# Start-up path: reciprocal standard deviation of the first two chunks moved to ScalarE and VectorE, and split waits for the early projection matmuls

A Trainium2 kernel in raw Bass for eight cores, reviewed for correctness before it was run.

## The reference

~~~python
import numpy as np
import jax
import jax.numpy as jnp
def _softmax(x, axis=-1):
    return jax.nn.softmax(x, axis=axis)
def _gelu(x):
    return jax.nn.gelu(x, approximate=True)
def _silu(x):
    return jax.nn.silu(x)
def _sigmoid(x):
    return jax.nn.sigmoid(x)
def _layernorm(x, axis=-1, eps=1e-5):
    m = jnp.mean(x, axis=axis, keepdims=True)
    v = jnp.var(x, axis=axis, keepdims=True)
    return (x - m) / jnp.sqrt(v + eps)
def _scatter_add(tgt, idx, src, axis=0):
    return tgt.at[idx].add(src)
def _segment_sum(src, seg, n):
    return jax.ops.segment_sum(src, seg, n)
kernel_name = 'mk_recurrent_d1_jaxref_1024_83c431'
def setup_inputs(seed: int = 0):
    np.random.seed(seed)
    _w = jnp.asarray
    def _L0_attn_setup():
        import jax, jax.numpy as jnp
        import numpy as np
        D_MODEL = 1024
        NHEAD = 16
        HEAD_DIM = D_MODEL // NHEAD
        WINDOW = 128
        BATCH = 2
        SEQ = 4096
        def _sliding_window_attention(q, k, v, window):
            B, H, S, D = q.shape
            W = window
            nc = S // W
            qc = q.reshape(B, H, nc, W, D)
            kb = k.reshape(B, H, nc, W, D)
            vb = v.reshape(B, H, nc, W, D)
            kprev = jnp.pad(kb, ((0, 0), (0, 0), (1, 0), (0, 0), (0, 0)))[:, :, :-1]
            vprev = jnp.pad(vb, ((0, 0), (0, 0), (1, 0), (0, 0), (0, 0)))[:, :, :-1]
            k2 = jnp.concatenate([kprev, kb], axis=3)
            v2 = jnp.concatenate([vprev, vb], axis=3)
            scores = jnp.einsum('bhcid,bhcjd->bhcij', qc, k2) / jnp.sqrt(jnp.asarray(D, dtype=q.dtype))
            i = jnp.arange(W)[:, None]
            j = jnp.arange(2 * W)[None, :]
            band = (j >= i + 1) & (j <= i + W)
            c = jnp.arange(nc)[:, None, None]
            valid = band[None] & ((c > 0) | (j[None] >= W))
            neg_inf = jnp.asarray(-jnp.inf, dtype=scores.dtype)
            scores = jnp.where(valid[None, None], scores, neg_inf)
            attn = jax.nn.softmax(scores, axis=-1)
            out = jnp.einsum('bhcij,bhcjd->bhcid', attn, v2)
            return out.reshape(B, H, S, D)
        key = jax.random.key(seed)
        kx, kq, kk, kv, ko = jax.random.split(key, 5)
        scale = 0.02
        return {'x': jax.random.normal(kx, (BATCH, SEQ, D_MODEL), dtype=jnp.float32), 'Wq': jax.random.normal(kq, (D_MODEL, D_MODEL), dtype=jnp.float32) * scale, 'Wk': jax.random.normal(kk, (D_MODEL, D_MODEL), dtype=jnp.float32) * scale, 'Wv': jax.random.normal(kv, (D_MODEL, D_MODEL), dtype=jnp.float32) * scale, 'Wo': jax.random.normal(ko, (D_MODEL, D_MODEL), dtype=jnp.float32) * scale}
    _L0_attn_in = _L0_attn_setup()
    def _L0_ffn_setup():
        import jax, jax.numpy as jnp
        import numpy as np
        INT8_MAX = 127.0
        def _absmax_scale(x, axes):
            amax = jnp.max(jnp.abs(x), axis=axes, keepdims=True)
            return jnp.maximum(amax, 1e-12) / INT8_MAX
        key = jax.random.key(seed)
        k1, k2 = jax.random.split(key)
        lhs = jax.random.normal(k1, (4, 8192, 1024), dtype=jnp.float32)
        rhs = jax.random.normal(k2, (1024, 1024), dtype=jnp.float32)
        return {'lhs': lhs, 'rhs': rhs}
    _L0_ffn_in = _L0_ffn_setup()
    _d = {
        "L0_attn_x": _L0_attn_in["x"],
        "L0_attn_Wq": _L0_attn_in["Wq"],
        "L0_attn_Wk": _L0_attn_in["Wk"],
        "L0_attn_Wv": _L0_attn_in["Wv"],
        "L0_attn_Wo": _L0_attn_in["Wo"],
        "L0_ffn_rhs": _L0_ffn_in["rhs"],
    }
    _x0 = _d["L0_attn_x"]
    _d["L0_attn_x"] = jax.random.normal(jax.random.fold_in(jax.random.key(seed), 1), (16, 2048, 1024), dtype=_x0.dtype)
    del _x0
    return _d
def reference(L0_attn_x, L0_attn_Wq, L0_attn_Wk, L0_attn_Wv, L0_attn_Wo, L0_ffn_rhs):
    def _L0_attn_ref(x, Wq, Wk, Wv, Wo):
        import jax, jax.numpy as jnp
        import numpy as np
        D_MODEL = 1024
        NHEAD = 16
        HEAD_DIM = D_MODEL // NHEAD
        WINDOW = 128
        BATCH = 2
        SEQ = 4096
        def _sliding_window_attention(q, k, v, window):
            B, H, S, D = q.shape
            W = window
            nc = S // W
            qc = q.reshape(B, H, nc, W, D)
            kb = k.reshape(B, H, nc, W, D)
            vb = v.reshape(B, H, nc, W, D)
            kprev = jnp.pad(kb, ((0, 0), (0, 0), (1, 0), (0, 0), (0, 0)))[:, :, :-1]
            vprev = jnp.pad(vb, ((0, 0), (0, 0), (1, 0), (0, 0), (0, 0)))[:, :, :-1]
            k2 = jnp.concatenate([kprev, kb], axis=3)
            v2 = jnp.concatenate([vprev, vb], axis=3)
            scores = jnp.einsum('bhcid,bhcjd->bhcij', qc, k2) / jnp.sqrt(jnp.asarray(D, dtype=q.dtype))
            i = jnp.arange(W)[:, None]
            j = jnp.arange(2 * W)[None, :]
            band = (j >= i + 1) & (j <= i + W)
            c = jnp.arange(nc)[:, None, None]
            valid = band[None] & ((c > 0) | (j[None] >= W))
            neg_inf = jnp.asarray(-jnp.inf, dtype=scores.dtype)
            scores = jnp.where(valid[None, None], scores, neg_inf)
            attn = jax.nn.softmax(scores, axis=-1)
            out = jnp.einsum('bhcij,bhcjd->bhcid', attn, v2)
            return out.reshape(B, H, S, D)
        B, S, E = x.shape
        q = (x @ Wq.T).reshape(B, S, NHEAD, HEAD_DIM).transpose(0, 2, 1, 3)
        k = (x @ Wk.T).reshape(B, S, NHEAD, HEAD_DIM).transpose(0, 2, 1, 3)
        v = (x @ Wv.T).reshape(B, S, NHEAD, HEAD_DIM).transpose(0, 2, 1, 3)
        attn_out = _sliding_window_attention(q, k, v, WINDOW)
        attn_out = attn_out.transpose(0, 2, 1, 3).reshape(B, S, E)
        return attn_out @ Wo.T
    def _L0_ffn_ref(lhs, rhs):
        import jax, jax.numpy as jnp
        import numpy as np
        INT8_MAX = 127.0
        def _absmax_scale(x, axes):
            amax = jnp.max(jnp.abs(x), axis=axes, keepdims=True)
            return jnp.maximum(amax, 1e-12) / INT8_MAX
        lhs_scale = _absmax_scale(lhs, (2,))
        rhs_scale = _absmax_scale(rhs, (0,))
        q_lhs = jnp.clip(jnp.round(lhs / lhs_scale), -INT8_MAX, INT8_MAX).astype(jnp.int8)
        q_rhs = jnp.clip(jnp.round(rhs / rhs_scale), -INT8_MAX, INT8_MAX).astype(jnp.int8)
        acc = jax.lax.dot_general(q_lhs, q_rhs, (((2,), (0,)), ((), ())), preferred_element_type=jnp.int32)
        return acc.astype(jnp.float32) * lhs_scale * rhs_scale
    x = L0_attn_x
    xn = _layernorm(x, axis=-1)
    s = _L0_attn_ref(xn, L0_attn_Wq, L0_attn_Wk, L0_attn_Wv, L0_attn_Wo)
    g = _silu(_L0_ffn_ref(xn, L0_ffn_rhs))
    x = x + s * g
    return x
~~~

## The kernel before

This version passed the check below.

~~~python
import numpy as np
import ml_dtypes
import concourse.bass as bass
import concourse.mybir as mybir
from concourse.bass_utils import run_bass_kernel_spmd
from contextlib import ExitStack
F32 = mybir.dt.float32
BF16 = mybir.dt.bfloat16
AF = mybir.ActivationFunctionType
ALU = mybir.AluOpType
AX = mybir.AxisListType
MAGIC = 12582912.0
NC = 32
NSEQ = 16
D = 1024
VW = 16 * 65
XS, XR, QLR, VR, NSM, LAG = 4, 3, 7, 6, 8, 2
MEAN, VAR, VE, Y0, YT, RSTD, AMAX, MX, LSH, REC, SQN, BNS = 0, 1, 2, 3, 4, 5, 6, 7, 8, 9, 10, 12
SMW = 24
C_MAGIC, C_NHALF, C_RST, C_RAM, C_RSC, C_RS, SMT = 192, 194, 196, 204, 212, 224, 240
NPRE, NTL = 6, 2
PE_MASK = (0, 1, 2)
class Tokens:
    def __init__(self, named=None):
        self.count = {}
        self.named = named if named is not None else {}
        self.emit = named is not None
    def add(self, sem, n, tag):
        c = self.count.get(sem, 0) + n
        self.count[sem] = c
        if tag is not None:
            self.named[(sem, tag)] = c
def halves(k, *idx):
    return [(k, i, h) for i in idx for h in range(2)]
def slot_gaps(c):
    s = c // 2
    x = [("KQ"[c % 2 == 0], s + 1, g) for g in range(4)]
    v, f, o = halves("V", c + 2), halves("F", c - LAG), halves("O", c - LAG)
    if c < 2:
        v4, v5 = halves("V", 4), halves("V", 5)
        return ([halves("TX", 4, 5), v4, halves("TR", 0) + v5[:1], v5[1:] + halves("TR", 1)],
                [halves("TR", 2), halves("TR", 3), halves("TR", 4) + [("RS", 0, 0)], halves("TR", 5)])[c]
    if c == 2:
        return [f[:1] + x[:1] + halves("TR", 6), x[1:2] + halves("TR", 7) + [("RS", 0, 1)], f[1:] + x[2:3], x[3:]]
    if c == 3:
        return [f[:1] + x[:1], f[1:] + x[1:2], x[2:3] + halves("O", 0), x[3:] + halves("O", 1)]
    if c >= NC - 2:
        return [f[:1], f[1:], o[:1], o[1:]]
    return [f[:1] + x[:1], f[1:] + x[1:3], x[3:] + v[:1] + o[:1], v[1:] + o[1:]]
def last_groups():
    return [g for k in "FO" for g in halves(k, *range(NC - LAG, NC))]
def pe_order():
    one = lambda gs: [("G", [g], range(8)) for g in gs]
    ks = lambda k, s: [(k, s, g) for g in range(4)]
    q0, q1, k0, k1 = ks("Q", 0), ks("Q", 1), ks("K", 0), ks("K", 1)
    v0, v1 = halves("V", 0, 1), halves("V", 2, 3)
    each = lambda gs, steps: [("G", [g], steps) for g in gs]
    out = one(halves("TX", 0, 1)) + [("G", q0, range(4))] + one(halves("TX", 2, 3))
    out += [("G", q1, range(4)), ("G", q0 + q1, range(4, 6))] + each(q0 + q1, range(6, 8))
    out += [("G", k0, range(4)), ("G", k1, range(4))] + each(k0 + k1, range(4, 8)) + one(halves("TL", 0, 1))
    out += [("G", v0, range(4)), ("G", v1, range(4)), ("G", v0 + v1, range(4, 6))] + each(v0 + v1, range(6, 8))
    out.insert(-2, ("S", 0, 0))
    for c in range(NC):
        for b, gap in enumerate(slot_gaps(c)):
            if c or b:
                out.append(("S", c, b))
                out.append(("A", c, b - 1) if b else ("A", c - 1, 3))
            out += one(gap)
    return out + [("A", NC - 1, 3)] + one(last_groups())
def evacuator(g):
    k, i, h = g
    if k == "TX" and i >= 4:
        return "a"
    if k == "TR":
        return "av"[h == 0 and i >= 6]
    if k in ("TX", "TL"):
        return "av"[h == 0]
    if k in ("Q", "K"):
        return "av"[i == 1]
    return "v" if k in "FO" else "a"
def build():
    nc = bass.Bass("TRN2", target_bir_lowering=False)
    dram = lambda n, shp, dt, k="ExternalInput": nc.dram_tensor(n, shp, dt, kind=k).ap()
    x_h = dram("x", [NC * 128, D], F32)
    w_hs = [dram(n, [D, D], F32) for n in ("wqt", "wkt", "wvt", "wot")]
    rhst_h = dram("rhst", [D, D], F32)
    mask_h = dram("mask", [128, 256], BF16)
    bias_h = dram("bias", [128, 256], BF16)
    ident_h = dram("ident", [128, 128], BF16)
    y_h = dram("y", [NC * 128, D], F32, "ExternalOutput")
    order = pe_order()
    groups = list(dict.fromkeys(g for o in order if o[0] == "G" for g in o[1]))
    wide = halves("TX", 2, 3) + halves("V", 0, 1) + halves("TL", 0, 1) + [(k, 1, g) for k in "QK" for g in range(4)]
    early = [g for g in groups if g in wide]
    bank, before = {}, {}
    for r, gs in enumerate(([g for g in groups if g not in early], early)):
        for i, g in enumerate(gs):
            bank[g] = 4 * r + i % 4
            if i >= 4:
                before[g] = gs[i - 4]
    with ExitStack() as es:
        sb = lambda n, cols, dt: es.enter_context(nc.sbuf_tensor(n, [128, cols], dt))
        wq, wk, wv, wo = [sb(n, 8192, BF16) for n in ("wq", "wk", "wv", "wo")]
        qrhs = sb("qrhs", 8192, BF16)
        xs = [sb(f"xs{i}", 1024, F32) for i in range(XS)]
        xr = [sb(f"xr{i}", 1024, F32) for i in range(XR)]
        xnr = [sb(f"xnr{i}", 1024, BF16) for i in range(2)]
        qlr = [sb(f"qlr{i}", 1024, BF16) for i in range(2)]
        xnt = [sb(f"xnt{i}", 2048, BF16) for i in range(2)]
        qlt = [sb(f"qlt{i}", 1024, BF16) for i in range(QLR)]
        qt = [sb(f"qt{i}", 2048, BF16) for i in range(2)]
        kt = [sb(f"kt{i}", 2048, BF16) for i in range(2)]
        vv = [sb(f"vv{i}", VW, BF16) for i in range(VR)]
        ee = [sb(f"ee{i}", 1024, BF16) for i in range(4)]
        ao = [sb(f"ao{i}", 1024, BF16) for i in range(2)]
        aot = [sb(f"aot{i}", 1024, BF16) for i in range(2)]
        zb, tb = sb("zz", 1024, F32), sb("tt", 1024, F32)
        zz, tt = [[t[:, h * 512:(h + 1) * 512] for h in range(2)] for t in (zb, tb)]
        gg = [sb(f"gg{i}", 1024, F32) for i in range(2)]
        rsb = sb("rsb", 1024, F32)
        mask = sb("mask_s", 256, BF16)
        bias = sb("bias_s", 256, BF16)
        ones = sb("ones_s", 128, F32)
        ident = sb("ident_s", 128, BF16)
        sm = sb("sm", SMT, F32)
        ps = lambda n, cols: es.enter_context(nc.psum_tensor(n, [128, cols], F32))
        pj = [ps(f"pj{i}", 512) for i in range(4)]
        psc = ps("psc", 1024)
        pav = [ps(f"pav{i}", 512) for i in range(2)]
        banks = [p[:] for p in pj + pav] + [psc[:, 0:512], psc[:, 512:1024]]
        names = ["t", "a", "v", "p", "lm", "li", "lb", "stl"]
        names += [f"w{w}{k}" for w in "qkvo" for k in range(8)]
        names += [f"lx{i}" for i in range(XS)] + [f"lr{i}" for i in range(XR)] + [f"st{i}" for i in range(XR)]
        names += [f"{n}{i}" for n in ("txn", "tql", "tao") for i in range(2)]
        names += [f"rh{i}" for i in range(8)]
        S = {n: es.enter_context(nc.semaphore("s_" + n)) for n in names}
        nc.const_aps.register(F32, MAGIC, sm[:, C_MAGIC:C_MAGIC + 1])
        block = es.enter_context(nc.Block())
        tok = [Tokens()]
        def op(fn, sem=None, tag=None, n=1):
            if tok[0].emit:
                i = fn()
                if sem is not None:
                    i.then_inc(S[sem], n)
            if sem is not None:
                tok[0].add(sem, n, tag)
        def need(eng, sem, tag):
            if tok[0].emit:
                eng.wait_ge(S[sem], tok[0].named[(sem, tag)])
        def landed(eng, sem, nth):
            if tok[0].emit:
                eng.wait_ge(S[sem], 16 * (nth + 1))
        def own(eng, sem):
            if tok[0].emit:
                eng.wait_ge(S[sem], tok[0].count[sem])
        def col(c, k, n=1):
            b = (c % NSM) * SMW + k
            return sm[:, b:b + n]
        def view(t, off, *dims):
            return bass.AP(t, off, [[t.shape[1], 128]] + [list(d) for d in dims])
        stage = [t[:] for t in gg + [zb, tb] + xr + gg[:1]]
        rst_bf = [aot[1][:], aot[0][:]] + [t[:, 0:512].bitcast(BF16) for t in stage[1:7]]
        def emptied(eng, g):
            need(eng, evacuator(g), ("ev",) + g)
        def load_x(sync, c):
            if c >= XS:
                need(sync, "v", ("ql", c - XS))
            op(lambda: sync.dma_start(xs[c % XS][:], x_h[c * 128:(c + 1) * 128, :]), f"lx{c % XS}", c, 16)
        def load_xr(sync, c):
            if c >= XR:
                landed(sync, f"st{c % XR}", c // XR - 1)
            else:
                need(sync, "t", ("TR", 7, 1))
            op(lambda: sync.dma_start(xr[c % XR][:], x_h[c * 128:(c + 1) * 128, :]), f"lr{c % XR}", c, 16)
        def t_xn(sync, c):
            need(sync, "v", ("xn", c))
            sp = c // 2 - 2
            need(sync, "t", ("V", 2 * sp + 1, 1))
            need(sync, "t", ("K", sp, 3))
            o = view(xnt[(c // 2) % 2], (c % 2) * 128, (256, 8), (1, 128))
            op(lambda: sync.dma_start_transpose(o, view(xnr[c % 2], 0, (128, 8), (1, 128))), f"txn{c % 2}", c, 16)
        def t_ql(sync, c):
            need(sync, "v", ("ql", c))
            if c >= QLR:
                need(sync, "t", ("F", c - QLR, 1))
            op(lambda: sync.dma_start_transpose(view(qlt[c % QLR], 0, (128, 8), (1, 128)),
                                                view(qlr[c % 2], 0, (128, 8), (1, 128))), f"tql{c % 2}", c, 16)
        def t_ao(sync, c):
            need(sync, "v", ("norm", c, 3))
            need(sync, "t", ("O", c - 2, 1) if c >= 2 else ("TR", 1 - c, 1))
            op(lambda: sync.dma_start_transpose(view(aot[c % 2], 0, (128, 8), (1, 128)),
                                                view(ao[c % 2], 0, (128, 8), (1, 128))), f"tao{c % 2}", c, 16)
        def store(sync, c):
            need(sync, "p", ("add", c, 1))
            op(lambda: sync.dma_start(y_h[c * 128:(c + 1) * 128, :], xr[c % XR][:]), f"st{c % XR}", c, 16)
        def store_last(sync):
            c = NC - 1
            for h, sem in enumerate((f"st{c % XR}", "stl")):
                need(sync, "pv"[h], ("add", c, h))
                op(lambda h=h: sync.dma_start(y_h[c * 128:(c + 1) * 128, h * 512:(h + 1) * 512],
                                              xr[c % XR][:, h * 512:(h + 1) * 512]), sem, c, 16)
        def load_rh(sync, i):
            if i == 7:
                need(sync, "p", ("rcast", 0))
            op(lambda: sync.dma_start(stage[i], rhst_h[i * 128:(i + 1) * 128, :]), f"rh{i}", 0, 16)
        def emit_sync(sync):
            for c in range(4):
                load_x(sync, c)
            landed(sync, "wk5", 0)
            load_x(sync, 4)
            load_x(sync, 5)
            landed(sync, "wv6", 0)
            for i in range(4):
                load_rh(sync, i)
            load_x(sync, 6)
            for i in range(4, 8):
                load_rh(sync, i)
            load_x(sync, 7)
            t_ql(sync, 2)
            t_ql(sync, 3)
            t_ao(sync, 0)
            t_ql(sync, 4)
            t_ql(sync, 5)
            t_ao(sync, 1)
            t_xn(sync, 6)
            for c in range(3):
                load_xr(sync, c)
            load_x(sync, 8)
            t_xn(sync, 7)
            t_ql(sync, 6)
            t_ql(sync, 7)
            t_ao(sync, 2)
            for c in range(4, NC):
                t_ao(sync, c - 1)
                if c == 4:
                    store(sync, 0)
                store(sync, c - 3)
                if c < NC - 5:
                    load_x(sync, c + 5)
                if c < NC - 4:
                    t_xn(sync, c + 4)
                    t_ql(sync, c + 4)
                load_xr(sync, c - 1)
            t_ao(sync, NC - 1)
            for c in (NC - 3, NC - 2):
                if c == NC - 2:
                    load_xr(sync, NC - 1)
                store(sync, c)
            store_last(sync)
            for i in range(XR):
                landed(sync, f"st{i}", (NC - 1 - i) // XR)
            landed(sync, "stl", 0)
        def bn(v, c):
            landed(v, f"lx{c % XS}", c // XS)
            for h in range(2):
                op(lambda h=h: v.bn_stats(col(c, BNS + 6 * h, 6), xs[c % XS][:, h * 512:(h + 1) * 512]), "v")
            own(v, "v")
            op(lambda: v.bn_aggr(col(c, MEAN, 2), col(c, BNS, 12)), "v", ("bn", c))
        def ev_t(eng, g):
            k, i, h = g
            need(eng, "t", g)
            if k == "TX":
                if i >= 4:
                    need(eng, "t", ("V", 2 * (i // 2 - 2) + 1, 1))
                dst = view(xnt[(i // 2) % 2], (i % 2) * 128 + h * 1024, (256, 4), (1, 128))
            elif k == "TL":
                dst = view(qlt[i % QLR], h * 512, (128, 4), (1, 128))
            else:
                dst = view(qrhs, i * 128 + h * 4096, (1024, 4), (1, 128))
            src = banks[bank[g]][:, 0:256].bitcast(BF16).rearrange("p (k t) -> p k t", t=128)
            if evacuator(g) == "v":
                op(lambda: eng.tensor_copy(dst, src), "v", ("ev",) + g)
            else:
                op(lambda: eng.copy(dst, src), "a", ("ev",) + g)
        def xn(v, c):
            need(v, "p", ("rstd", {3: 2, 5: 4}.get(c, c)))
            if 2 <= c < NPRE + 2:
                need(v, "t", ("TX", c - 2, 1))
            elif c >= 2:
                landed(v, f"txn{c % 2}", (c - 2 - NPRE) // 2)
            op(lambda: v.tensor_scalar(xnr[c % 2][:], xs[c % XS][:], col(c, MEAN), col(c, RSTD),
                                       ALU.subtract, ALU.mult), "v", ("xn", c))
        def amax(v, c):
            need(v, "a", ("cen", c))
            op(lambda: v.reduce_max(col(c, AMAX), xs[c % XS][:], AX.X, apply_absolute_value=True), "v")
            need(v, "p", ("rstd", {3: 2, 5: 4}.get(c, c)))
            own(v, "v")
            op(lambda: v.tensor_scalar(col(c, MX), col(c, AMAX), col(c, RSTD), 1e-12, ALU.mult, ALU.max), "v")
            own(v, "v")
            op(lambda: v.reciprocal(col(c, REC), col(c, MX)), "v")
            op(lambda: v.tensor_scalar_mul(col(c, LSH), col(c, MX), 0.5 / 127.0), "v", ("lsh", c))
            own(v, "v")
            op(lambda: v.tensor_scalar(col(c, SQN), col(c, REC), -127.0, col(c, RSTD), ALU.mult, ALU.mult),
               "v", ("sq", c))
        def ql(v, c):
            need(v, "a", ("qp", c))
            if 2 <= c < NTL + 2:
                need(v, "t", ("TL", c - 2, 1))
            elif c >= 2:
                landed(v, f"tql{c % 2}", (c - 2 - NTL) // 2)
            op(lambda: v.tensor_scalar(qlr[c % 2][:], xs[c % XS][:], -MAGIC, None, ALU.add), "v", ("ql", c))
        def msk(v, c, b):
            need(v, "a", ("exp", c, b))
            if c == 3 and b == 0:
                landed(v, "lm", 0)
            e = ee[b]
            if c % NSEQ:
                a = view(e, 0, (256, 4), (1, 256))
                m = view(mask, 0, (0, 4), (1, 256))
            else:
                a = view(e, 128, (256, 4), (1, 128))
                m = view(mask, 128, (0, 4), (1, 128))
            op(lambda: v.tensor_tensor(a, a, m, ALU.mult), "v", ("mask", c, b))
        def norm(v, c, b):
            need(v, "t", ("A", c, b))
            if b == 0:
                if c >= 2:
                    landed(v, f"tao{c % 2}", c // 2 - 1)
            p = pav[b % 2]
            rc = sm[:, C_RS + 4 * (b % 2):C_RS + 4 * (b % 2) + 4]
            op(lambda: v.reciprocal(rc, view(p, 64, (66, 4))), "v")
            own(v, "v")
            op(lambda: v.tensor_tensor(view(ao[c % 2], b * 256, (64, 4), (1, 64)), view(p, 0, (66, 4), (1, 64)),
                                       bass.AP(sm, C_RS + 4 * (b % 2), [[SMT, 128], [1, 4], [0, 64]]), ALU.mult),
               "v", ("norm", c, b))
        def zev(v, c, h):
            need(v, "t", ("F", c, h))
            if c == 0:
                emptied(v, ("RS", 0, h))
            else:
                need(v, "v", ("g", c - 1, h))
            op(lambda: v.scalar_tensor_tensor(zz[h], banks[bank["F", c, h]], col(c, LSH),
                                              rsb[:, h * 512:(h + 1) * 512], ALU.mult, ALU.mult),
               "v", ("ev", "F", c, h))
        def gate(v, c, h):
            need(v, "a", ("tanh", c, h))
            g = gg[c % 2][:, h * 512:(h + 1) * 512]
            op(lambda: v.scalar_tensor_tensor(g, g, 1.0, zz[h], ALU.add, ALU.mult), "v", ("g", c, h))
        def t1(v, c, h):
            need(v, "t", ("O", c, h))
            need(v, "v", ("g", c, h))
            if c:
                need(v, "p", ("add", c - 1, h))
            op(lambda: v.tensor_tensor(tt[h], banks[bank["O", c, h]], gg[c % 2][:, h * 512:(h + 1) * 512],
                                       ALU.mult), "v", ("ev", "O", c, h))
        def add_last(v):
            c = NC - 1
            landed(v, f"lr{c % XR}", c // XR)
            own(v, "v")
            r = xr[c % XR][:, 512:1024]
            op(lambda: v.tensor_tensor(r, tt[1], r, ALU.add), "v", ("add", c, 1))
        def rabs(v, i):
            landed(v, f"rh{i}", 0)
            op(lambda: v.reduce_max(sm[:, C_RAM + i:C_RAM + i + 1], stage[i], AX.X,
                                    apply_absolute_value=True), "v")
        def rscale(v, i):
            ram, rsc, rst = [sm[:, o + i:o + i + 2] for o in (C_RAM, C_RSC, C_RST)]
            own(v, "v")
            op(lambda: v.tensor_scalar(ram, ram, 1e-12, None, ALU.max), "v")
            own(v, "v")
            op(lambda: v.reciprocal(rsc, ram), "v")
            op(lambda: v.tensor_scalar_mul(rst, ram, 1.0 / 127.0), "v")
            own(v, "v")
            op(lambda: v.tensor_scalar_mul(rsc, rsc, 127.0), "v", ("rsc", i))
        def rdiag(v, h):
            need(v, "v", ("rsc", 4 * h + 2))
            if h == 0:
                landed(v, "li", 0)
            op(lambda: v.tensor_tensor(view(rsb, h * 512, (128, 4), (1, 128)), view(ident, 0, (0, 4), (1, 128)),
                                       bass.AP(sm, C_RST + 4 * h, [[SMT, 128], [1, 4], [0, 128]]), ALU.mult),
               "v", ("rdiag", h))
        def evac_v(v, g):
            k, i, h = g
            if k in ("Q", "K"):
                need(v, "t", g)
                dst = (qt if k == "Q" else kt)[i % 2]
                op(lambda: v.tensor_copy(dst[:, h * 512:(h + 1) * 512], banks[bank[g]]), "v", ("ev",) + g)
            elif k == "F":
                zev(v, i, h)
            elif k == "O":
                t1(v, i, h)
            elif evacuator(g) == "v":
                ev_t(v, g)
        def emit_vector(v):
            op(lambda: v.memset(sm[:, C_MAGIC:C_MAGIC + 1], MAGIC), "v")
            op(lambda: v.memset(sm[:, C_NHALF:C_NHALF + 1], -0.5), "v", ("const", 0))
            op(lambda: v.memset(ones[:], 1.0), "v", ("const", 1))
            for i in range(VR):
                op(lambda i=i: v.memset(view(vv[i], 64, (65, 16)), 1.0), "v", ("ones", i))
            bn(v, 0)
            bn(v, 1)
            xn(v, 0)
            evac_v(v, ("TX", 0, 0))
            xn(v, 1)
            evac_v(v, ("TX", 1, 0))
            bn(v, 2)
            bn(v, 3)
            amax(v, 0)
            xn(v, 2)
            xn(v, 3)
            ql(v, 0)
            evac_v(v, ("TX", 2, 0))
            evac_v(v, ("TX", 3, 0))
            amax(v, 1)
            ql(v, 1)
            amax(v, 2)
            evac_v(v, ("Q", 1, 0))
            evac_v(v, ("Q", 1, 1))
            amax(v, 3)
            evac_v(v, ("Q", 1, 2))
            evac_v(v, ("Q", 1, 3))
            for g in range(4):
                evac_v(v, ("K", 1, g))
            evac_v(v, ("TL", 0, 0))
            evac_v(v, ("TL", 1, 0))
            bn(v, 4)
            bn(v, 5)
            ql(v, 2)
            ql(v, 3)
            xn(v, 4)
            xn(v, 5)
            amax(v, 4)
            amax(v, 5)
            rabs(v, 0)
            early = {(0, 0): [(rabs, 1), (rscale, 0), (rabs, 2), (rabs, 3), (rscale, 2)], (0, 1): [(rabs, 4)],
                     (0, 2): [(rabs, 5), (rscale, 4)], (0, 3): [(rabs, 6)], (1, 0): [(rabs, 7), (rscale, 6)]}
            extra = {(0, 2): [(rdiag, 0)], (0, 3): [(bn, 6)], (1, 0): [(rdiag, 1)], (1, 1): [(ql, 4)],
                     (1, 2): [(xn, 6), (ql, 5)], (1, 3): [(bn, 7)], (2, 0): [(amax, 6)], (2, 1): [(xn, 7)], (2, 2): [(ql, 6)], (2, 3): [(amax, 7)],
                     (3, 1): [(ql, 7)]}
            held, gates = None, []
            for c in range(NC):
                ln = 4 <= c < NC - 4
                for b, gap in enumerate(slot_gaps(c)):
                    if held:
                        evac_v(v, held)
                        if held[0] == "F":
                            gates.append(held[1:])
                        held = None
                    if b:
                        norm(v, c, b - 1)
                    elif c:
                        norm(v, c - 1, 3)
                    for f, i in early.get((c, b), []):
                        f(v, i)
                    if c not in PE_MASK:
                        msk(v, c, b)
                    if ln and b == 0:
                        bn(v, c + 4)
                    for g in gates:
                        gate(v, *g)
                    gates = []
                    for f, i in extra.get((c, b), []):
                        f(v, i)
                    if ln and b == 1:
                        xn(v, c + 4)
                    if ln and b == 2:
                        ql(v, c + 4)
                    todo = [g for g in gap if evacuator(g) == "v"]
                    if b == 3 and todo:
                        held = todo.pop()
                    for g in todo:
                        evac_v(v, g)
                        if g[0] == "F":
                            gates.append(g[1:])
                    if ln and b == 1:
                        amax(v, c + 4)
            evac_v(v, held)
            norm(v, NC - 1, 3)
            for c in range(NC - LAG, NC):
                for f in (zev, gate):
                    for h in range(2):
                        f(v, c, h)
            for c in range(NC - LAG, NC):
                for h in range(2):
                    t1(v, c, h)
            add_last(v)
        def cen(a, c):
            need(a, "v", ("bn", c))
            need(a, "v", ("xn", c))
            op(lambda: a.activation(xs[c % XS][:], xs[c % XS][:], AF.Identity, scale=-1.0, bias=col(c, MEAN)),
               "a", ("cen", c))
        def qp(a, c):
            need(a, "v", ("sq", c))
            op(lambda: a.activation(xs[c % XS][:], xs[c % XS][:], AF.Copy, scale=col(c, SQN), bias=MAGIC),
               "a", ("qp", c))
        def ev_qk(a, k, s, g):
            need(a, "t", (k, s, g))
            dst = (qt if k == "Q" else kt)[s % 2]
            op(lambda: a.copy(dst[:, g * 512:(g + 1) * 512], banks[bank[k, s, g]]), "a", ("ev", k, s, g))
        def ev_v(a, c, h):
            need(a, "t", ("V", c, h))
            if h == 0 and c < VR:
                need(a, "v", ("ones", c))
            op(lambda: a.copy(view(vv[c % VR], h * 8 * 65, (65, 8), (1, 64)),
                              banks[bank["V", c, h]].rearrange("p (n d) -> p n d", d=64)), "a", ("ev", "V", c, h))
        def ex(a, c, b):
            need(a, "t", ("S", c, b))
            if c:
                need(a, "t", ("A", c - 1, b))
            if c % NSEQ:
                o, i = ee[b][:], psc[:]
            else:
                o, i = view(ee[b], 128, (256, 4), (1, 128)), view(psc, 128, (256, 4), (1, 128))
            op(lambda: a.activation(o, i, AF.Exp, scale=0.125), "a", ("exp", c, b))
        def th(a, c, h):
            need(a, "v", ("ev", "F", c, h))
            if c == 0:
                need(a, "p", ("rcast", 7))
            if c >= 2:
                need(a, "v", ("ev", "O", c - 2, h))
            op(lambda: a.activation(gg[c % 2][:, h * 512:(h + 1) * 512], zz[h][:], AF.Tanh), "a", ("tanh", c, h))
        def evac_a(a, g):
            k, i, h = g
            if k in ("Q", "K"):
                ev_qk(a, *g)
            elif k == "V":
                ev_v(a, i, h)
            elif k == "RS":
                need(a, "t", g)
                op(lambda: a.copy(rsb[:, h * 512:(h + 1) * 512], banks[bank[g]]), "a", ("ev",) + g)
            elif evacuator(g) == "a":
                ev_t(a, g)
        def emit_scalar(a):
            op(lambda: a.dma_start(ident[:], ident_h[:]), "li", 0, 16)
            op(lambda: a.dma_start(bias[:], bias_h[:]), "lb", 0, 16)
            op(lambda: a.dma_start(mask[:], mask_h[:]), "lm", 0, 16)
            op(lambda: a.preload_act_table(AF.Exp))
            need(a, "v", ("const", 0))
            evac_a(a, ("TX", 0, 1))
            cen(a, 0)
            evac_a(a, ("TX", 1, 1))
            cen(a, 1)
            qp(a, 0)
            evac_a(a, ("TX", 2, 1))
            evac_a(a, ("TX", 3, 1))
            cen(a, 2)
            cen(a, 3)
            qp(a, 1)
            for g in range(4):
                ev_qk(a, "Q", 0, g)
            qp(a, 2)
            qp(a, 3)
            for g in range(4):
                ev_qk(a, "K", 0, g)
            evac_a(a, ("TL", 0, 1))
            evac_a(a, ("TL", 1, 1))
            cen(a, 4)
            cen(a, 5)
            for g in halves("V", 0, 1):
                evac_a(a, g)
            ex(a, 0, 0)
            for g in halves("V", 2, 3):
                evac_a(a, g)
            extra = {(0, 1): [(qp, 4)], (0, 2): [(qp, 5)], (1, 3): [(cen, 6)], (2, 1): [(qp, 6)], (2, 2): [(cen, 7)], (3, 0): [(qp, 7)]}
            tanhs = []
            for c in range(NC):
                ln = 4 <= c < NC - 4
                for b, gap in enumerate(slot_gaps(c)):
                    if c or b:
                        ex(a, c, b)
                    for g in tanhs:
                        th(a, *g)
                    if ln and b == 1:
                        cen(a, c + 4)
                    if ln and b == 2:
                        qp(a, c + 4)
                    for f, i in extra.get((c, b), []):
                        f(a, i)
                    for g in gap:
                        evac_a(a, g)
                    tanhs = [g[1:] for g in gap if g[0] == "F"]
            for g in last_groups():
                if g[0] == "F":
                    th(a, *g[1:])
        def group_steps(t, g):
            k, i, j = g
            p = banks[bank[g]]
            if k == "RS":
                yield [lambda: t.matmul(p, ones[:], rsb[:, j * 512:(j + 1) * 512], start=True, stop=True)]
            elif k[0] == "T":
                src = {"TX": xnr[i % 2], "TL": qlr[i % 2]}.get(k, rst_bf[i] if k == "TR" else None)
                o, n = p[:, 0:256].bitcast(BF16), 4
                yield [(lambda m=m: t.transpose(o[:, m * 128:(m + 1) * 128],
                                                src[:, (j * n + m) * 128:(j * n + m + 1) * 128], ident[:]))
                       for m in range(n)]
            elif k in "QK":
                w = wq if k == "Q" else wk
                for kc in range(8):
                    yield [(lambda kc=kc, m=m: t.matmul(
                        p[:, m * 256:(m + 1) * 256],
                        w[:, kc * 1024 + (2 * j + m) * 128:kc * 1024 + (2 * j + m + 1) * 128],
                        xnt[i % 2][:, kc * 256:(kc + 1) * 256],
                        start=(kc == 0 and m == 0), stop=(kc == 7), skip_group_check=True)) for m in range(2)]
            else:
                src, off, step, w = {"V": (xnt[(i // 2) % 2], (i % 2) * 128, 256, wv), "F": (qlt[i % QLR], 0, 128, qrhs),
                                     "O": (aot[i % 2], 0, 128, wo)}[k]
                for kc in range(8):
                    yield [lambda kc=kc: t.matmul(p[:], src[:, off + kc * step:off + kc * step + 128],
                                                  w[:, kc * 1024 + j * 512:kc * 1024 + (j + 1) * 512],
                                                  start=(kc == 0), stop=(kc == 7))]
        def pe_ready(t, g):
            k, i, j = g
            if g in before:
                emptied(t, before[g])
            if k == "TX" and j == 0:
                if i == 0:
                    landed(t, "li", 0)
                need(t, "v", ("xn", i))
            if k == "TL" and j == 0:
                need(t, "v", ("ql", i))
            if k == "TR" and j == 0:
                need(t, "p", ("rcast", i))
            if k == "RS":
                need(t, "v", ("rdiag", j))
            chunks = [2 * i, 2 * i + 1] if k in "QK" else [i] if k == "V" else []
            for c in chunks if j == 0 else []:
                if c < NPRE:
                    for h in range(2):
                        emptied(t, ("TX", c, h))
                else:
                    landed(t, f"txn{c % 2}", (c - NPRE) // 2)
            if k == "F":
                if j == 0 and i >= NTL:
                    landed(t, f"tql{i % 2}", (i - NTL) // 2)
                for h in range(2):
                    if j == 0 and i < NTL:
                        emptied(t, ("TL", i, h))
                    if i == 0:
                        emptied(t, ("TR", 4 * j + 3, h))
            if k == "O" and j == 0:
                landed(t, f"tao{i % 2}", i // 2)
                if i == 0:
                    for kc in range(8):
                        landed(t, f"wo{kc}", 0)
        def pe_groups(t, gs, ks):
            w = gs[0][0].lower()
            arriving = gs[0][1] < (4 if w == "v" else 2) and w in "qkv"
            steps = [list(group_steps(t, g)) for g in gs]
            for kc in ks:
                if arriving:
                    landed(t, f"w{w}{kc}", 0)
                for g, st in zip(gs, steps):
                    if kc >= len(st):
                        continue
                    if kc == 0:
                        pe_ready(t, g)
                    for n, f in enumerate(st[kc]):
                        last = kc == len(st) - 1 and n == len(st[kc]) - 1
                        op(f, "t" if last else None, g)
        def pe_scores(t, c, b):
            if b:
                need(t, "a", ("exp", c, b - 1))
            elif c:
                need(t, "a", ("exp", c - 1, 3))
            else:
                for g in early[-4:]:
                    emptied(t, g)
            if b == 0 and c % 2 == 0:
                for k in "QK":
                    emptied(t, (k, c // 2, 3))
            s, o = c // 2, (c % 2) * 128
            todo = []
            if c in PE_MASK:
                if c == 0 and b == 0:
                    landed(t, "lb", 0)
                p0 = 128 * (c % NSEQ == 0)
                for r in range(2):
                    todo.append(lambda r=r: t.matmul(view(psc, r * 512 + p0, (256, 2), (1, 256 - p0)), ident[:],
                                                     view(bias, p0, (0, 2), (1, 256 - p0)), start=True, stop=False,
                                                     skip_group_check=True))
            for m in (2 * b, 2 * b + 1):
                for part in range(2):
                    if part == 0 and c % NSEQ == 0:
                        continue
                    kk, ko = (kt[s % 2], o) if part else ((kt[s % 2], 0) if c % 2 else (kt[(s + 1) % 2], 128))
                    for r in range(2):
                        rows = slice(r * 64, r * 64 + 64)
                        q0 = r * 512 + (m % 2) * 256 + part * 128
                        todo.append(lambda m=m, kk=kk, ko=ko, rows=rows, q0=q0: t.matmul(
                            psc[:, q0:q0 + 128], kk[rows, m * 256 + ko:m * 256 + ko + 128],
                            qt[s % 2][rows, m * 256 + o:m * 256 + o + 128], start=c not in PE_MASK, stop=True,
                            skip_group_check=c in PE_MASK))
            for n, f in enumerate(todo):
                op(f, "t" if n == len(todo) - 1 else None, ("S", c, b))
        def pe_av(t, c, b):
            if c in PE_MASK:
                need(t, "a", ("exp", c, b))
            else:
                need(t, "v", ("mask", c, b))
            if b >= 2:
                need(t, "v", ("norm", c, b - 2))
            elif c:
                need(t, "v", ("norm", c - 1, b + 2))
            if b == 0:
                need(t, "a", ("ev", "V", c, 1))
            e, p = ee[b], pav[b % 2]
            todo = []
            for n in range(4):
                h = 4 * b + n
                e0 = (h % 2) * 512 + (n // 2) * 256
                vc = vv[c % VR][:, h * 65:h * 65 + 65]
                vp = vv[(c - 1) % VR][:, h * 65:h * 65 + 65]
                out = p[:, n * 66:n * 66 + 65]
                both = c % NSEQ != 0
                if both:
                    todo.append(lambda out=out, e0=e0, vp=vp: t.matmul(out, e[:, e0:e0 + 128], vp,
                                                                      start=True, stop=False))
                todo.append(lambda out=out, e0=e0, vc=vc, both=both: t.matmul(
                    out, e[:, e0 + 128:e0 + 256], vc, start=not both, stop=True))
            for n, f in enumerate(todo):
                op(f, "t" if n == len(todo) - 1 else None, ("A", c, b))
        def emit_tensor(t):
            for o in order:
                if o[0] == "G":
                    pe_groups(t, o[1], o[2])
                elif o[0] == "S":
                    pe_scores(t, o[1], o[2])
                else:
                    pe_av(t, o[1], o[2])
        def rstd(p, c, n=1):
            need(p, "v", ("bn", c + n - 1))
            if c == 0:
                need(p, "v", ("const", 0))
            f = lambda k: bass.AP(sm, (c % NSM) * SMW + k, [[SMT, 128], [SMW, n]])
            nh = bass.AP(sm, C_NHALF, [[SMT, 128], [0, n]])
            op(lambda: p.tensor_scalar(f(VE), f(VAR), 1e-5, 1.0, ALU.add, ALU.mult), "p")
            own(p, "p")
            op(lambda: p.tensor_tensor(f(Y0), f(VE), nh, ALU.pow), "p")
            own(p, "p")
            op(lambda: p.tensor_tensor(f(YT), f(Y0), f(VE), ALU.mult), "p")
            own(p, "p")
            op(lambda: p.tensor_tensor(f(YT), f(YT), f(Y0), ALU.mult), "p")
            own(p, "p")
            op(lambda: p.tensor_scalar(f(YT), f(YT), -0.5, 1.5, ALU.mult, ALU.add), "p")
            own(p, "p")
            op(lambda: p.tensor_tensor(f(RSTD), f(YT), f(Y0), ALU.mult), "p", ("rstd", c))
        def add(p, c, h):
            need(p, "v", ("ev", "O", c, h))
            if h == 0:
                landed(p, f"lr{c % XR}", c // XR)
            r = xr[c % XR][:, h * 512:(h + 1) * 512]
            op(lambda: p.tensor_tensor(r, tt[h], r, ALU.add), "p", ("add", c, h))
        def rq_p(p, i):
            need(p, "v", ("rsc", i - i % 2))
            st = stage[i]
            op(lambda: p.tensor_scalar(st, st, sm[:, C_RSC + i:C_RSC + i + 1], MAGIC, ALU.mult, ALU.add),
               "p", ("rq", i))
        def rcast(p, i):
            own(p, "p")
            op(lambda: p.tensor_scalar(rst_bf[i], stage[i], -MAGIC, 1.0, ALU.add, ALU.mult),
               "p", ("rcast", i))
        def load_w(p, w, rows):
            t, src = (wq, wk, wv, wo)[w], w_hs[w]
            for kc in rows:
                op(lambda kc=kc: p.dma_start(t[:, kc * 1024:(kc + 1) * 1024], src[kc * 128:(kc + 1) * 128, :]),
                   f"w{'qkvo'[w]}{kc}", 0, 16)
        def emit_gpsimd(p):
            landed(p, "lx0", 0)
            load_w(p, 0, range(2))
            rstd(p, 0)
            rstd(p, 1)
            load_w(p, 0, range(2, 8))
            rstd(p, 2, 2)
            load_w(p, 1, range(8))
            load_w(p, 2, range(8))
            rstd(p, 4, 2)
            for i in range(8):
                rq_p(p, i)
                rcast(p, i)
                if i == 5:
                    rstd(p, 6)
                    load_w(p, 3, range(4))
            rstd(p, 7)
            load_w(p, 3, range(4, 8))
            held = None
            for c in range(3, NC):
                for b, gap in enumerate(slot_gaps(c)):
                    todo = [held] if held else []
                    held = None
                    for g in gap:
                        if g[0] == "O":
                            todo.append(g)
                    if b == 3:
                        held = todo.pop()
                    if b == 0 and 4 <= c < NC - 4:
                        for g in todo:
                            add(p, *g[1:])
                        rstd(p, c + 4)
                        todo = []
                    for g in todo:
                        add(p, *g[1:])
            add(p, *held[1:])
            for g in last_groups()[2 * LAG:-1]:
                add(p, *g[1:])
        programs = [emit_sync, emit_vector, emit_scalar, emit_tensor, emit_gpsimd]
        for f in programs:
            f(None)
        tok[0] = Tokens(tok[0].named)
        @block.sync
        def _(sync):
            emit_sync(sync)
        @block.vector
        def _(vector):
            emit_vector(vector)
        @block.scalar
        def _(scalar):
            emit_scalar(scalar)
        @block.tensor
        def _(tensor):
            emit_tensor(tensor)
        @block.gpsimd
        def _(gpsimd):
            emit_gpsimd(gpsimd)
    return nc
_NC_CACHE = [None]
def kernel(L0_attn_x, L0_attn_Wq, L0_attn_Wk, L0_attn_Wv, L0_attn_Wo, L0_ffn_rhs):
    x = np.ascontiguousarray(np.asarray(L0_attn_x, dtype=np.float32)).reshape(8, NC * 128, D)
    tr = lambda w: np.ascontiguousarray(np.asarray(w, dtype=np.float32).T)
    bf = ml_dtypes.bfloat16
    jj = np.arange(128)[:, None]
    ii = np.arange(128)[None, :]
    shared = {
        "wqt": tr(L0_attn_Wq), "wkt": tr(L0_attn_Wk), "wvt": tr(L0_attn_Wv), "wot": tr(L0_attn_Wo),
        "rhst": tr(L0_ffn_rhs),
        "mask": np.concatenate([jj > ii, jj <= ii], axis=1).astype(bf),
        "bias": np.where(np.concatenate([jj > ii, jj <= ii], axis=1), 0.0, -1e30).astype(bf),
        "ident": np.eye(128).astype(bf),
    }
    if _NC_CACHE[0] is None:
        _NC_CACHE[0] = build()
    in_maps = [{"x": x[i], **shared} for i in range(8)]
    res = run_bass_kernel_spmd(_NC_CACHE[0], in_maps, core_ids=list(range(8)))
    out = np.stack([np.asarray(r["y"]) for r in res.results], axis=0)
    return out.reshape(16, 2048, 1024).astype(np.float32)
~~~

## The change

The change shortens the time to the first matmul. For chunks 0 and 1, ScalarE takes a square root of the variance plus epsilon, and VectorE takes its reciprocal and applies one Newton step, so GpSimd can issue all of the Wq loads at once. The early Q, K and V groups on TensorE now wait for the first half of the transposed activations before step 0. They wait for the second half at step 4, where it is first read.

~~~diff
--- before.py
+++ after.py
@@ -14,11 +14,11 @@
 NSEQ = 16
 D = 1024
 VW = 16 * 65
 XS, XR, QLR, VR, NSM, LAG = 4, 3, 7, 6, 8, 2
-MEAN, VAR, VE, Y0, YT, RSTD, AMAX, MX, LSH, REC, SQN, BNS = 0, 1, 2, 3, 4, 5, 6, 7, 8, 9, 10, 12
+MEAN, VAR, VE, Y0, YT, RSTD, AMAX, MX, LSH, REC, SQN, SD, BNS = 0, 1, 2, 3, 4, 5, 6, 7, 8, 9, 10, 11, 12
 SMW = 24
-C_MAGIC, C_NHALF, C_RST, C_RAM, C_RSC, C_RS, SMT = 192, 194, 196, 204, 212, 224, 240
+C_MAGIC, C_NHALF, C_RST, C_RAM, C_RSC, C_RS, C_EPS, SMT = 192, 194, 196, 204, 212, 224, 232, 240
 NPRE, NTL = 6, 2
 PE_MASK = (0, 1, 2)
 class Tokens:
     def __init__(self, named=None):
@@ -271,10 +271,22 @@
             if evacuator(g) == "v":
                 op(lambda: eng.tensor_copy(dst, src), "v", ("ev",) + g)
             else:
                 op(lambda: eng.copy(dst, src), "a", ("ev",) + g)
+        def rstd_v(v, c):
+            op(lambda: v.tensor_scalar(col(c, VE), col(c, VAR), 1e-5, 1.0, ALU.add, ALU.mult), "v")
+            need(v, "a", ("root", c))
+            op(lambda: v.reciprocal(col(c, Y0), col(c, SD)), "v")
+            own(v, "v")
+            op(lambda: v.tensor_scalar(col(c, YT), col(c, Y0), col(c, Y0), col(c, VE), ALU.mult, ALU.mult), "v")
+            own(v, "v")
+            op(lambda: v.tensor_scalar(col(c, YT), col(c, YT), -0.5, 1.5, ALU.mult, ALU.add), "v")
+            own(v, "v")
+            op(lambda: v.tensor_tensor(col(c, RSTD), col(c, YT), col(c, Y0), ALU.mult), "v", ("rstd", c))
+        def scaled(v, c):
+            need(v, "v" if c < 2 else "p", ("rstd", {3: 2, 5: 4}.get(c, c)))
         def xn(v, c):
-            need(v, "p", ("rstd", {3: 2, 5: 4}.get(c, c)))
+            scaled(v, c)
             if 2 <= c < NPRE + 2:
                 need(v, "t", ("TX", c - 2, 1))
             elif c >= 2:
                 landed(v, f"txn{c % 2}", (c - 2 - NPRE) // 2)
@@ -282,9 +294,9 @@
                                        ALU.subtract, ALU.mult), "v", ("xn", c))
         def amax(v, c):
             need(v, "a", ("cen", c))
             op(lambda: v.reduce_max(col(c, AMAX), xs[c % XS][:], AX.X, apply_absolute_value=True), "v")
-            need(v, "p", ("rstd", {3: 2, 5: 4}.get(c, c)))
+            scaled(v, c)
             own(v, "v")
             op(lambda: v.tensor_scalar(col(c, MX), col(c, AMAX), col(c, RSTD), 1e-12, ALU.mult, ALU.max), "v")
             own(v, "v")
             op(lambda: v.reciprocal(col(c, REC), col(c, MX)), "v")
@@ -382,15 +394,18 @@
             elif evacuator(g) == "v":
                 ev_t(v, g)
         def emit_vector(v):
             op(lambda: v.memset(sm[:, C_MAGIC:C_MAGIC + 1], MAGIC), "v")
+            op(lambda: v.memset(sm[:, C_EPS:C_EPS + 1], 1e-5), "v")
             op(lambda: v.memset(sm[:, C_NHALF:C_NHALF + 1], -0.5), "v", ("const", 0))
             op(lambda: v.memset(ones[:], 1.0), "v", ("const", 1))
             for i in range(VR):
                 op(lambda i=i: v.memset(view(vv[i], 64, (65, 16)), 1.0), "v", ("ones", i))
             bn(v, 0)
+            rstd_v(v, 0)
             bn(v, 1)
             xn(v, 0)
+            rstd_v(v, 1)
             evac_v(v, ("TX", 0, 0))
             xn(v, 1)
             evac_v(v, ("TX", 1, 0))
             bn(v, 2)
@@ -473,8 +488,11 @@
             for c in range(NC - LAG, NC):
                 for h in range(2):
                     t1(v, c, h)
             add_last(v)
+        def root(a, c):
+            need(a, "v", ("bn", c))
+            op(lambda: a.activation(col(c, SD), col(c, VAR), AF.Sqrt, bias=sm[:, C_EPS:C_EPS + 1]), "a", ("root", c))
         def cen(a, c):
             need(a, "v", ("bn", c))
             need(a, "v", ("xn", c))
             op(lambda: a.activation(xs[c % XS][:], xs[c % XS][:], AF.Identity, scale=-1.0, bias=col(c, MEAN)),
@@ -523,10 +541,13 @@
         def emit_scalar(a):
             op(lambda: a.dma_start(ident[:], ident_h[:]), "li", 0, 16)
             op(lambda: a.dma_start(bias[:], bias_h[:]), "lb", 0, 16)
             op(lambda: a.dma_start(mask[:], mask_h[:]), "lm", 0, 16)
+            op(lambda: a.preload_act_table(AF.Sqrt))
+            need(a, "v", ("const", 0))
+            root(a, 0)
+            root(a, 1)
             op(lambda: a.preload_act_table(AF.Exp))
-            need(a, "v", ("const", 0))
             evac_a(a, ("TX", 0, 1))
             cen(a, 0)
             evac_a(a, ("TX", 1, 1))
             cen(a, 1)
@@ -614,10 +635,9 @@
                 need(t, "v", ("rdiag", j))
             chunks = [2 * i, 2 * i + 1] if k in "QK" else [i] if k == "V" else []
             for c in chunks if j == 0 else []:
                 if c < NPRE:
-                    for h in range(2):
-                        emptied(t, ("TX", c, h))
+                    emptied(t, ("TX", c, 0))
                 else:
                     landed(t, f"txn{c % 2}", (c - NPRE) // 2)
             if k == "F":
                 if j == 0 and i >= NTL:
@@ -631,8 +651,14 @@
                 landed(t, f"tao{i % 2}", i // 2)
                 if i == 0:
                     for kc in range(8):
                         landed(t, f"wo{kc}", 0)
+        def pe_half(t, g):
+            k, i, j = g
+            chunks = [2 * i, 2 * i + 1] if k in "QK" else [i]
+            for c in chunks if j == 0 else []:
+                if c < NPRE:
+                    emptied(t, ("TX", c, 1))
         def pe_groups(t, gs, ks):
             w = gs[0][0].lower()
             arriving = gs[0][1] < (4 if w == "v" else 2) and w in "qkv"
             steps = [list(group_steps(t, g)) for g in gs]
@@ -643,8 +669,10 @@
                     if kc >= len(st):
                         continue
                     if kc == 0:
                         pe_ready(t, g)
+                    if kc == 4 and g[0] in "QKV":
+                        pe_half(t, g)
                     for n, f in enumerate(st[kc]):
                         last = kc == len(st) - 1 and n == len(st[kc]) - 1
                         op(f, "t" if last else None, g)
         def pe_scores(t, c, b):
@@ -718,10 +746,8 @@
                 else:
                     pe_av(t, o[1], o[2])
         def rstd(p, c, n=1):
             need(p, "v", ("bn", c + n - 1))
-            if c == 0:
-                need(p, "v", ("const", 0))
             f = lambda k: bass.AP(sm, (c % NSM) * SMW + k, [[SMT, 128], [SMW, n]])
             nh = bass.AP(sm, C_NHALF, [[SMT, 128], [0, n]])
             op(lambda: p.tensor_scalar(f(VE), f(VAR), 1e-5, 1.0, ALU.add, ALU.mult), "p")
             own(p, "p")
@@ -755,12 +781,10 @@
                 op(lambda kc=kc: p.dma_start(t[:, kc * 1024:(kc + 1) * 1024], src[kc * 128:(kc + 1) * 128, :]),
                    f"w{'qkvo'[w]}{kc}", 0, 16)
         def emit_gpsimd(p):
             landed(p, "lx0", 0)
-            load_w(p, 0, range(2))
-            rstd(p, 0)
-            rstd(p, 1)
-            load_w(p, 0, range(2, 8))
+            need(p, "v", ("const", 0))
+            load_w(p, 0, range(8))
             rstd(p, 2, 2)
             load_w(p, 1, range(8))
             load_w(p, 2, range(8))
             rstd(p, 4, 2)
~~~

## The check

The check is the build for the chip, then a run in the instruction-level simulator with its race detector on. The run must end, and the outputs must be finite and agree with the reference within bounds. The ways it can end:

A. it passes
B. a data race: two accesses to the same memory (SBUF, PSUM or DRAM) that nothing orders, a PSUM bank conflict among them
C. a semaphore race: a wait that different increments can meet, or an increment or clear that is not ordered with a wait and can change what the wait sees
D. deadlock or hang: instructions wait on each other for ever, whether the build finds the cycle, the simulator stops, or the run times out
E. NaN or inf turns up in an output or on the way
F. wrong values: finite, but they differ from the reference by more than the check allows
G. a read of memory that was never written or still holds another tile's data, or an access out of bounds
H. the build refuses the kernel: no space, an operand or instruction that the hardware rules do not allow, or a check of the builder such as low-precision accumulation
I. the chip stops the program with an error

## The review, before the run

**Scratch columns.** `SD` is 11, between `SQN` at 10 and `BNS` at 12, and was free. `C_EPS` is 232, while `C_RS` uses 224 to 231 and `SMT` is 240. Nothing overlaps.

**Constants.** The `C_EPS` memset is the second VectorE instruction and `("const", 0)` is now the third. ScalarE waits for `("const", 0)` before `root`, and GpSimd waits for it before its first `rstd`. Both are safe.

**Tokens.** `scaled` uses semaphore `v` for chunks 0 and 1 and `p` for the others. GpSimd still records tags 2, 4, 6, 7 and upward. Every name that is waited on exists.

**Deadlock.** `root(0)` needs `("bn", 0)`, and `rstd_v(0)` needs `root(0)`. `root(1)` needs `bn(1)`, which VectorE issues after `rstd_v(0)` and before it waits for `root(1)`. ScalarE runs both roots before any `TX` evacuation. There is no cycle.

**Split PE waits.** `ev_t` writes half h of `xnt` at `h * 1024` with step 256, so half 1 holds kc 4 to 7. `pe_half` runs at `kc == 4`, before that step's matmul. The `j == 0` group comes first in every list, including `q0 + q1` over `range(4, 6)`. Bank reuse is still guarded by `emptied(t, before[g])`: Q(0,1), for example, waits for TX(0,1) by itself. This is safe.

**Tables and numerics.** The Sqrt table is preloaded before the roots and Exp again afterwards. Identity, Copy and Tanh are available with Exp, as before. The Newton step y·(1.5 − 0.5·y²·ve) is correct and cleans up the table's square root error.

**VectorE on its own results.** This is the place that deserves the least trust. The file puts a semaphore wait between a VectorE write and a VectorE read of the same bytes: `own(v, "v")` before `bn_aggr`, between the steps of `amax`, in `norm`, in `rscale` and in `add_last`, and `need(v, "v", ("g", c, h))` in `t1`. The Trainium skill's VectorE page says that the drain between instructions does not make a same-engine read-after-write safe.

Inside `rstd_v` the later steps are covered. The `own` after the reciprocal covers both `Y0` and `VE`, and the next two cover `YT`.

The first instruction is not covered:

`op(lambda: v.tensor_scalar(col(c, VE), col(c, VAR), 1e-5, 1.0, ALU.add, ALU.mult), "v")`

It reads `VAR`, which `op(lambda: v.bn_aggr(col(c, MEAN, 2), col(c, BNS, 12)), "v", ("bn", c))` writes.

- **Chunk 0.** The four constant memsets and six `vv` memsets bring `v` to 10. The two `bn_stats` make 11 and 12, `own` waits for 12, and `bn_aggr` makes 13. The `VE` instruction comes next. VectorE has waited only for 12, and it needs 13.
- **The wait on the root.** `need(v, "a", ("root", c))` would give that order, because ScalarE waits for `("bn", c)` first. It stands after the read, so it orders only the reciprocal and what follows it.
- **Chunk 1.** The stats are 19 and 20, `own` waits for 20, and `bn_aggr` is 21. `xn(v, 0)` waits for `("rstd", 0)`, which is 18. The `VE` instruction then reads `VAR` of chunk 1 without a wait for 21.

The old GpSimd path did not have this hole: its `need(p, "v", ("bn", c + n - 1))` came before the read of `VAR`. Placing `own(v, "v")` first in `rstd_v`, or moving the wait on `root` above the `VE` instruction, would close it.

The race detector should report the unordered write and read of `sm` on VectorE. If it trusted program order within an engine, the kernel would pass with correct values.

Chances: A 12, B 80, C 1, D 1, E 1, F 1, G 2, H 2, I 0.

Forecast: B

## The result

The version failed with a data race.

~~~text
RaceCondition: Single-core race (core 0)
READ(sm) without proper synchronization with prior op WRITE(sm) which is DVE instruction #13, but this READ is only synchronized with DVE instructions through #12.
Prior Instruction I-552 : DVE BNStatsAggregate out=[dt.float32@sm_set:[[240, 128], [1, 2]]] in=[dt.float32@sm_set+12:[[240, 128], [1, 12]]]  update:S[s_v]++1
Current Instruction I-553 : DVE TensorScalarPtr out=[dt.float32@sm_set+2:[[240, 128], [1, 1]]] in=[dt.float32@sm_set+1:[[240, 128], [1, 1]], 0.00001, 1] op0=AluOpType.add reverse0=False op1=AluOpType.mult reverse1=False apply_transpose=False is_tensor_scalar_addr=False is_scalar_tensor_tensor=False is_tensor_tensor_scan=False negate_second_output=False  update:S[s_v]++1
~~~

## The repair

A later version passed the same check. Against the failing version:

~~~diff
--- before.py
+++ after.py
@@ -273,6 +273,7 @@
             else:
                 op(lambda: eng.copy(dst, src), "a", ("ev",) + g)
         def rstd_v(v, c):
+            own(v, "v")
             op(lambda: v.tensor_scalar(col(c, VE), col(c, VAR), 1e-5, 1.0, ALU.add, ALU.mult), "v")
             need(v, "a", ("root", c))
             op(lambda: v.reciprocal(col(c, Y0), col(c, SD)), "v")
~~~

## Why

**The fault.** `rstd_v` opens with `op(lambda: v.tensor_scalar(col(c, VE), col(c, VAR), 1e-5, 1.0, ALU.add, ALU.mult), "v")`. It reads `VAR`, which `bn` has just written with `op(lambda: v.bn_aggr(col(c, MEAN, 2), col(c, BNS, 12)), "v", ("bn", c))`. Both run on VectorE and no semaphore wait that covers the write lies between them. The checker does not count program order on the engine as synchronization here.

**The counts.** Each VectorE instruction raises `v` by one. The memsets of `C_MAGIC`, `C_EPS`, `C_NHALF` and `ones` are 1 to 4, and the six `vv` memsets are 5 to 10. For chunk 0 the two `bn_stats` are 11 and 12. The `own(v, "v")` inside `bn` then waits for 12, and `bn_aggr` is 13. The read of `VAR` follows with nothing newer than 12 waited for.

The message gives the same figures: the prior write is "DVE instruction #13" and the read "is only synchronized with DVE instructions through #12". The operands agree too. The write is `sm` from column 0, two wide (`MEAN` and `VAR`). The read is column 1 (`VAR`), with output to column 2 (`VE`).

**Why the wait on the root does not help.** ScalarE's `root` waits for `("bn", c)`, so `need(v, "a", ("root", c))` would order VectorE after `bn_aggr`. It stands one line below the read and protects only what follows it, from the reciprocal on.

The version before had the read of `VAR` on GpSimd, behind `need(p, "v", ("bn", c + n - 1))`. When the computation moved to VectorE, the producer and the consumer came onto one engine, and no wait took the place of that one.

**Chunk 1 by count.** `rstd_v(v, 0)` takes 14 to 18. The stats of chunk 1 are 19 and 20, `own` waits for 20, `bn_aggr` is 21 and `xn(v, 0)` is 22. The read of chunk 1's `VAR` is 23 and still has only 20 behind it. The one message printed is about chunk 0, so a report for chunk 1 is not run.

**The repair.** One line is added, `own(v, "v")`, at the head of `rstd_v`. For chunk 0 it waits for 13, the `bn_aggr` itself. For chunk 1 it waits for 22, which covers 21. This is a real ordering through the completion count, so it cures the fault and does not merely quiet the check. The rest of the kernel is unchanged in the repair, and that version passed. The split PE waits, the table preloads and the reordered Wq loads therefore had no part in the failure.

**Not settled.** Moving `need(v, "a", ("root", c))` above the `VE` instruction should also order the read, at the cost of waiting for ScalarE sooner; not run. No values from the failing version are shown, so whether its output would have been right in the simulator is unknown.

## On a chip

It may do harm on a chip: the Trainium skill's VectorE page reports that on trn2 a `[P,1]` statistic used by the very next VectorE instruction as its scalar operand, with no semaphore, was read stale in every trial. Chunk 0 has the same back-to-back shape, but with `bn_aggr` as the writer and `VAR` as a one-element tensor input, a pairing that page does not list as measured; a stale `VAR` would spoil `VE` and so the Newton step of `RSTD`. In chunk 1 `xn(v, 0)` stands between the two, and the page says that one intervening VectorE instruction removed the effect in the cases it measured.

## The review in hindsight

The review named the cause and the letter. The step that decided it was counting `v` up to the read: "VectorE has waited only for 12, and it needs 13", the same two numbers as in the message. It also asked where the wait on `root` stands, not only whether it exists, and saw that "It stands after the read".

Comparing with the old GpSimd path showed which wait had been lost in the move. The first of its two proposed fixes, `own(v, "v")` first in `rstd_v`, is the line that the later version added. Its count for chunk 1 also holds by the code, though no run reported that one.

## What to carry to other kernels

When a computation moves from one engine to the engine that produces its input, the old cross-engine wait goes away and another wait that implies the producer's completion, such as one on the engine's own semaphore, or an explicit drain has to replace it. The Trainium skill's VectorE page says that the drain between instructions does not make such a read safe. For each first read in the moved code, count the producer's semaphore value and look above the read for a wait of at least that value, for a wait on another engine that itself waited for it, or for an explicit drain after the producer. A wait that implies the order but stands one line below the read protects only what follows it.
